# Patch-embedding transformer with retention, linear attention and mixture-of-experts layers

A Trainium2 kernel in raw Bass, and a series of changes to it. Each change is traced through the code, then its result is given.

After setup blocks that load and fold the weights, `nc.Fori(0, ITERS)` runs eight iterations, each with two rounds of two image groups of `NB` = 2 images. The tensor, scalar and vector engines each walk the merged list `ORDER` and issue their own operations; waits use per-group semaphores, with `at` giving the count that each semaphore has at the start of the operation's layer. Each group has its own four PSUM banks and SBUF buffers. `G.keys` and `G.arena` are two tensors at one place: images, linear-attention keys and `G.p` use the arena, and the split tower keys use `G.keys`. The Pool engine clears that region between uses and counts its memsets in `zeroed`, on which the key writers wait.

## The inputs

The reference program's inputs, by name, type and shape:

~~~text
x: float32 [64, 3, 224, 224]
cls_tok: float32 [1, 1, 128]
L0_tok_conv_w: float32 [768, 128]
L0_tok_conv_b: float32 [128]
L0_tok_cls_token: float32 [1, 1, 128]
L0_tok_pos_embed: float32 [1, 197, 128]
L0_tok_ln1_w: float32 [4, 128]
L0_tok_ln1_b: float32 [4, 128]
L0_tok_qkv_w: float32 [4, 128, 384]
L0_tok_qkv_b: float32 [4, 384]
L0_tok_proj_w: float32 [4, 128, 128]
L0_tok_proj_b: float32 [4, 128]
L0_tok_ln2_w: float32 [4, 128]
L0_tok_ln2_b: float32 [4, 128]
L0_tok_fc1_w: float32 [4, 128, 256]
L0_tok_fc1_b: float32 [4, 256]
L0_tok_fc2_w: float32 [4, 256, 128]
L0_tok_fc2_b: float32 [4, 128]
L0_tok_norm_w: float32 [128]
L0_tok_norm_b: float32 [128]
L0_attn_Wq: float32 [128, 128]
L0_attn_Wk: float32 [128, 128]
L0_attn_Wv: float32 [128, 128]
L0_ffn_Wg: float32 [128, 8]
L0_ffn_W1: float32 [8, 128, 512]
L0_ffn_b1: float32 [8, 512]
L0_ffn_W2: float32 [8, 512, 128]
L0_ffn_b2: float32 [8, 128]
L0_ffn_ln_g: float32 [128]
L0_ffn_ln_b: float32 [128]
L0_ffn_out_g: float32 [128]
L0_ffn_out_b: float32 [128]
L1_attn_basis: float32 [128, 128]
L1_attn_shared_q_w: float32 [128, 128]
L1_attn_shared_k_w: float32 [128, 128]
L1_attn_v_coeffs: float32 [128, 128]
L1_attn_o_coeffs: float32 [128, 128]
L1_attn_decay_logits: float32 [4]
L1_attn_out_scale: float32 []
L1_ffn_gate_w: float32 [128, 8]
L1_ffn_gate_b: float32 [8]
L1_ffn_w1: float32 [8, 128, 256]
L1_ffn_b1: float32 [8, 256]
L1_ffn_w2: float32 [8, 256, 128]
L1_ffn_b2: float32 [8, 128]
~~~

## The kernel

This version passes the check below. Parts that the changes do not touch are left out, as marked.

~~~python
from contextlib import ExitStack
from math import log, sqrt
import concourse.bass as bass
import numpy as np
from concourse import mybir
F32, F32R, BF16, U32 = mybir.dt.float32, mybir.dt.float32r, mybir.dt.bfloat16, mybir.dt.uint32
ALU = mybir.AluOpType
ACT = mybir.ActivationFunctionType
X = mybir.AxisListType.X
BATCH, CH, IMG, PATCH, D = 64, 3, 224, 16, 128
GRID = IMG // PATCH
DEPTH, HEADS, HD, MLP = 4, 8, 16, 256
TOK = GRID * GRID + 2
TT = TOK // 2
NB = 2
NG = 2
NC = NB * TOK
U = 2 * NB
ROUNDS = 2
ITERS = BATCH // (NB * NG * ROUNDS)
E = 8
F0, F1 = 512 // D, 256 // D
HALF = PATCH // 2
XW = IMG - HALF
CK = 2 * CH * PATCH
EPS = 1e-5
TINY = 1e-24
LIFT = 2.0 ** 20
RING = 6
LH = 4
TW = 3 * TT
VEC = {}
# ... lines 33 to 40 left out
NV = _at
# ... lines 42 to 65 left out
LONG, SHORT, LOW = 0.67, 0.34, 0.09
WIDE_A, READ_A, WIDE_V = 0.47, 0.38, 0.48
def normalized(add, after, square=True):
    if square:
        after = add("act", "square", 0, WIDE_A, after)
    return add("dve", "scale", 0, WIDE_V, add("act", "rstd", 0, 0.99, add("pe", "stat", 0, LONG, after)))
def centered(add, after):
    after = add("act", "center_read", 0, 0.76, add("pe", "center", 0, LONG, after))
    return normalized(add, after, square=False)
def conv_ops(add, last, n):
    for b in range(NB):
        last = add("dve", "conv_h", b, 0.4, add("pe", "conv", b, 2.7, last))
    return last
def qkv_ops(add, last, n):
# ... lines 80 to 83 left out
    v = add("act", "v_read", 0, 0.48, vp)
    k += [add("act", "k_read", h, WIDE_A, prod[2 + h // 4]) for h in range(4, HEADS)]
    qb = [add("dve", "q_split", i, 0.95, q[i]) for i in range(2)]
    low = [add("dve", "k_low", h, 0.54, k[h]) for h in range(HEADS)]
    ends, mx = [], []
    for h in range(HEADS):
        free = [v] if h == 0 else [low[-1]] if h == 1 else [mx[h - 4 // NB]]
        p = add("pe", "smax", h, 0.36, k[h], qb[h // 4], *free)
        mx.append(add("dve", "max", h, 0.88, p))
    mt = add("dve", "max_parts", 0, 0.31, mx[-1])
    rows = add("pe", "max_rows", 0, 0.35, mt)
    return [add("dve", "q_shift", g, 0.54, rows) for g in range(2)][1]
def attn_ops(add, last, n):
    e, av, oread, dn = [], [], [], []
    K = HEADS * NB
    for k in range(K):
        st = add("pe", "st", k, 4 * LOW, last, *e[k - 2:k - 1] if k >= 2 else [])
        e.append(add("act", "exp", k, READ_A, st, *([av[(k - RING) // 4]] if k >= RING else [])))
        if k >= 5 and k % 4 == 1:
            av.append(add("pe", "av", (k - 5) // 4, 0.82, e[k - 2]))
        if k == 4 * NB + 3:
            oread.append(add("act", "o_read", 0, READ_A, av[NB - 1]))
        if k == 4 * NB + 5:
            dn.append(add("pe", "headsum", 0, LONG, oread[0]))
        if k == 4 * NB + 7:
            r = add("act", "rsum", 0, 0.9, dn[0])
            on0 = add("dve", "o_scale", 0, WIDE_V, r)
    av.append(add("pe", "av", 2 * NB - 1, 0.82, e[-1]))
    oread.append(add("act", "o_read", 1, READ_A, av[-1]))
    p0 = add("pe", "proj", 0, LONG, on0, e[-2])
    dn.append(add("pe", "headsum", 1, LONG, oread[1]))
    r = add("act", "rsum", 1, 0.9, dn[1])
    on1 = add("dve", "o_scale", 1, WIDE_V, r)
    p1 = add("pe", "proj", 1, LONG, on1)
    return add("dve", "proj_add", 0, 0.55, p1)
# ... lines 119 to 157 left out
def moe_ops(add, last, n):
# ... lines 159 to 165 left out
    def bank_free():
        return ring[-2:-1]
# ... lines 168 to 185 left out
        cb.append(add("act", "spread_read", e, READ_A, c, *([term[e - 2]] if e >= 2 else [])))
        ring.append(cb[-1])
    fill_down(E * ft - 2)
    fill_down(E * ft - 1)
    return term[-1]
def signals(kind, n):
    ln = {"sq": 1, "stat_psum": 1, "log": 1, "rstd": 1, "z": 1}
    ft = F0 if n == 0 else F1
    return {
        "conv": {"conv_psum": NB, "h": NB + 1, "zeroed": 6},
        "ln_h": ln,
        "ln_z": ln,
        "ln_full": ln | {"cen_psum": 1, "cen": 1},
        "qkv": {"qk_psum": 4, "q": 2, "q_high": 2, "q_parts": 2, "k": HEADS, "k_low": HEADS, "v_psum": 1, "v": 1,
                "smax_psum": HEADS, "max": HEADS, "mt_hi": 1, "mt": 1, "mrow_psum": 2, "q_aug": 2},
        "attn": {"st_psum": HEADS * NB, "exp": HEADS * NB, "av_psum": 2 * NB, "o": 2, "sum_psum": 2, "log": 2,
                 "rsum": 2, "o_norm": 2, "proj_psum": 1, "h": 1},
        "mlp": {"fc1_psum": 2, "hid": 2, "fc2_psum": 1, "h": 1},
        "tower_out": {"affine": 1, "h": 1, "zeroed": 1},
        "retention": {"qk_psum": 2, "q": 2, "q_bf": 2, "v_psum": 1, "v": 1, "smax_psum": NB, "max": NB, "mt_hi": 1,
                      "mt": 1, "st_psum": NB, "exp": NB, "av_psum": 1, "sum_psum": 1, "log": 1, "rsum": 1,
                      "o_norm": 1, "h": 1},
        "linear": {"qk_psum": 2, "sq": 2, "stat_psum": 2, "floor": 2, "log": 2, "rstd": 2, "q": 1, "k": LH,
                   "v_psum": 1, "v": 1, "st_psum": LH * NB, "decayed": LH * NB, "av_psum": NB, "o": 1, "proj_psum": 1,
                   "h": 1},
        "moe": {"gate_psum": 1, "logit": 1, "top": U, "topi": U, "gap": 1, "egap": 1, "g": 9, "mid": 1, "parts": 1,
                "gateT_psum": 1, "gateT": 1, "up_psum": E * (ft + 1), "up_read": E * (ft + 1), "down": E * ft,
                "term": E, "acc": E - 1},
        "moe0_out": {"s": 1, "sq": 1, "stat_psum": 1, "log": 1, "rstd": 1, "z": 1, "affine": 1, "h": 1},
        "moe1_out": {"h": 1, "out_psum": 1, "out_sb": 1},
    }[kind]
# ... lines 217 to 221 left out
        def add(engine, name, i, us, *follows):
            ops.append((engine, name, i, us, [f for f in follows if f is not None], kind, n, rnd, begins))
            return len(ops) - 1
# ... lines 225 to 251 left out
TABLES = {"rstd": "log", "exp": "log", "rsum": "log", "rnorm": "log", "gap_exp": "log", "gelu": "gelu", "hid_tanh": "tanh"}
HANDOVER = {("pe", "act"): 0.2, ("pe", "dve"): 0.2, ("act", "pe"): 0.28, ("dve", "pe"): 0.28, ("act", "dve"): 0.15,
            ("dve", "act"): 0.15, ("dve", "dve"): 0.13, ("act", "act"): 0.05, ("pe", "pe"): 0.0}
YIELD = 0.2
AHEAD = 12.0
# ... lines 257 to 286 left out
def tower_kernel(nc, x, conv_w, pos_t, vecs, w_qk, w_v, w_v_pad, w_p, w_fc1, w_fc2, w_ret, w_lin, coef, gates, gate_b,
                 decay_logits, m0_w1, m0_w2, m1_w1, m1_w2, consts, out):
    OPS, NAMES = stream()
    ORDER = merged(OPS)
    with ExitStack() as ctx:
        def sb(name, shape, dt=F32):
            return ctx.enter_context(nc.sbuf_tensor(name, shape, dt))
        def sem(name):
            return ctx.enter_context(nc.semaphore(name))
# ... lines 296 to 326 left out
        def v(name, k=0, n=1):
            return vec[:, VEC[name][0] + k:VEC[name][0] + k + n]
        KW = HEADS * NC
        groups = []
        for g in range(NG):
            G = Group()
            groups.append(G)
            t = "AB"[g]
            place = -(-nc.sbuf_base // 32) * 32
            G.keys = sb(f"keys{t}", [D, 2 * KW], F32R)
            G.arena = nc.alloc_sbuf_tensor_at(f"arena{t}", [D, 2 * KW], F32, offset=place)
            G.k_high, G.k_low = (G.keys[:, i * KW:(i + 1) * KW].rearrange("p (h n) -> p h n", h=HEADS) for i in range(2))
            assert NB * GRID * XW <= 2 * KW
            G.x = G.arena[:, 0:NB * GRID * XW].rearrange("p (b y w) -> p b y w", b=NB, y=GRID)
            G.k = G.arena[:, 0:KW].rearrange("p (h n) -> p h n", h=HEADS)
            G.p = G.arena[:, KW:2 * KW].rearrange("p (s n) -> p s n", s=HEADS)
            G.q_parts = sb(f"q_parts{t}", [D, 4, NC], F32R)
            G.q = sb(f"q{t}", [D, 2, NC])
            G.cb = G.q
            G.o = G.q
            G.q_bf = sb(f"q_bf{t}", [D, 2, NC], BF16)
            G.acc = G.q_bf[:, :, :].rearrange("p g n -> p (g n)").bitcast(F32)
            G.h = sb(f"h{t}", [D, NC])
            G.z = sb(f"z{t}", [D, NC])
# ... lines 351 to 364 left out
            G.ps = ctx.enter_context(nc.psum_tensor(f"ps{t}", [D, 4, 512], F32))
# ... lines 366 to 377 left out
        XWAIT = NB * 2 * CH * 16
# ... lines 379 to 390 left out
        with nc.Block() as block:
            @block.sync
            def _(sp):
                n = 0
                for half in range(2):
                    src = conv_w.rearrange("(k h j) d -> h k j d", h=2, j=HALF)[half]
                    sp.dma_start(cw[half * CK // 2:(half + 1) * CK // 2], src).then_inc(s_load, 16)
                for dst, src in ((vec[:, :], vecs), (wqk[:, :, :, :], w_qk), (wv[:, :, :], w_v), (st_wvp, w_v_pad),
                                 (wp[:, :, :, :], w_p), (fc1[:, :, :], w_fc1), (fc2[:, :, :, :], w_fc2),
                                 (wret[:, :, :], w_ret), (wlin[:, :, :], w_lin), (st_coef, coef), (wg[:, :, :], gates),
                                 (gb[:, 1, :], gate_b), (st_dl[:, 0], decay_logits),
                                 (w1[0][:, :, :], m0_w1), (w2[0][:, :, :], m0_w2), (w1[1][:, :, :], m1_w1),
                                 (w2[1][:, :, :], m1_w2), (ident[:, :], consts["ident"]),
                                 (center[:, :], consts["center"]), (meanm[:, :], consts["mean"]),
                                 (ones[:, :], consts["ones"]), (headsum[:, :], consts["headsum"]),
                                 (st_expert, consts["expert"]), (st_mqk, consts["mask_qk"]),
                                 (st_mkq, consts["mask_kq"]), (key_decay[:, :], consts["key_decay"]),
                                 (st_steps, consts["steps"]), (st_future, consts["future"]),
                                 (iota[:, :], consts["iota"]), (halves[:, :], consts["halves"]), (st_pos[:, 1:TOK], pos_t)):
                    sp.dma_start(dst, src).then_inc(s_load, 16)
                    n += 1
                load_images(sp, groups[0], 0)
                sp.wait_ge(s_load, 16 * (n + 2))
                sp.wait_ge(groups[0].x_in, XWAIT)
            @block.gpsimd
            def _(pool):
                for G in groups:
                    pool.memset(G.va[:, :, :, :], 0.0)
                    pool.memset(G.mt[:, :, :, :], 0.0)
                    pool.memset(G.cc[:, :, :], 0.0)
                pool.memset(eps[:, 0:1], EPS)
                pool.memset(eps[:, 1:2], 0.5 * log(LIFT)).then_inc(s_const, 1)
                pool.wait_ge(s_const, 1)
        with nc.Block() as block:
            @block.vector
            def _(dve):
                for G in groups:
                    dve.memset(G.va[:, :, :, HD:HD + 1], 1.0).then_inc(s_const, 1)
                dve.wait_ge(s_const, 3)
                for G in groups:
                    for b in range(NB):
                        dve.memset(G.va[0:1, 2 * b, :, :], 0.0)
                dve.tensor_copy(identb[:, :], ident[:, :])
                dve.tensor_copy(expertb[:, :, :], st_expert)
                dve.tensor_copy(mask_qk[:, :, :], st_mqk)
                dve.tensor_copy(mask_kq[:, :, :], st_mkq)
                for w, n, at in ((cw[:, :, :], HALF, 0), (wp[:, :, :, :].rearrange("p l g d -> p (l g) d"), 2 * DEPTH, 8),
                                 (fc2[:, :, :, :].rearrange("p l g d -> p (l g) d"), 2 * DEPTH, 16),
                                 (w2[0][:, :, :], E * F0, 24)):
                    k = w.shape[0]
                    dve.tensor_reduce(st_mean[0:k, at:at + n], w, X, ALU.add).then_inc(s_fold, 1)
                dve.wait_ge(s_fold, 4)
                dve.tensor_scalar(st_mean[:, 8:56], st_mean[:, 8:56], 1.0 / D, None, ALU.mult)
                dve.tensor_scalar(st_mean[0:CK, 0:8], st_mean[0:CK, 0:8], 1.0 / D, None, ALU.mult).then_inc(s_fold, 1)
                dve.wait_ge(s_fold, 5)
                for w, n, at in ((cw[:, :, :], HALF, 0), (wp[:, :, :, :].rearrange("p l g d -> p (l g) d"), 2 * DEPTH, 8),
                                 (fc2[:, :, :, :].rearrange("p l g d -> p (l g) d"), 2 * DEPTH, 16),
                                 (w2[0][:, :, :], E * F0, 24)):
                    k = w.shape[0]
                    dve.tensor_tensor(w, w, st_mean[0:k, at:at + n].unsqueeze(2).to_broadcast([k, n, D]), ALU.subtract)
                dve.tensor_scalar(st_pos[:, 2:TOK], st_pos[:, 2:TOK], v("conv_b"), None, ALU.add)
                dve.tensor_tensor(st_pos[:, 1:2], st_pos[:, 1:2], v("cls_in"), ALU.add)
                dve.memset(st_pos[:, 0:1], 0.0).then_inc(s_fold, 1)
                dve.wait_ge(s_fold, 6)
            @block.scalar
            def _(act):
                act.preload_act_table_set("natural_log_exp_and_others")
                act.activation(st_dl[:, 1], st_dl[:, 0], ACT.Exp, scale=-1.0).then_inc(s_ps, 1)
                act.wait_ge(s_ps, 1)
                act.activation(st_dl[:, 2], st_dl[:, 1], ACT.Ln, bias=ones[0:TT, 0:1]).then_inc(s_ps, 1)
                act.wait_ge(s_ps, 2)
                act.activation(st_dl[:, 1], st_dl[:, 2], ACT.Copy, scale=-1.0).then_inc(s_ps, 1)
                act.wait_ge(s_ps, 3)
                for h in range(LH):
                    act.activation(decay[:, h, :], st_steps, ACT.Exp, scale=st_dl[:, 1, h:h + 1]).then_inc(s_ps, 1)
                act.wait_ge(s_ps, 3 + LH)
        with nc.Block() as block:
            @block.tensor
            def _(pe):
                col = 0
                for l in range(DEPTH):
                    for g in range(4):
                        pe.matmul(psA[:, 0, col:col + 1], wqk[:, l, g, :], v("ln1_b", l), start=True, stop=True)
                        col += 1
                for l in range(DEPTH):
                    for g in range(2):
                        pe.matmul(psA[:, 0, col:col + 1], st_wvp[:, l, g, :], v("ln1_b", l), start=True, stop=True)
                        col += 1
                for l in range(DEPTH):
                    for f in range(2):
                        pe.matmul(psA[:, 0, col:col + 1], fc1[:, l, f * D:(f + 1) * D], v("ln2_b", l), start=True, stop=True)
                        col += 1
                for f in range(E * F0):
                    pe.matmul(psA[:, 0, col:col + 1], w1[0][:, f, :], v("ln_b"), start=True, stop=True)
                    col += 1
                pe.matmul(psA[:, 1, 0:TOK], center[:, :], st_pos, start=True, stop=True)
                pe.matmul(psA[0:TT, 2, 0:E], v("ln_b").to_broadcast([D, TT]), wg[:, 0, :], start=True, stop=True)
                pe.matmul(psA[:, 3, 0:E], center[:, :], v("m0_b2", 0, E), start=True, stop=True)
                pe.matmul(psB[:, 0, 0:DEPTH], center[:, :], v("fc2_b", 0, DEPTH), start=True, stop=True)
                pe.matmul(psB[:, 1, 0:D], st_coef[:, 0, :], st_coef[:, 1, :], start=True, stop=True)
                pe.matmul(psB[:, 2, 0:D], st_coef[:, 2, :], st_coef[:, 0, :], start=True, stop=True).then_inc(s_ps, 1)
                pe.wait_ge(s_ps, 4 + LH)
            @block.vector
            def _(dve):
                for h in range(LH):
                    last = dve.tensor_tensor(decay[:, h, :], decay[:, h, :], st_future, ALU.mult)
                last.then_inc(s_fold, 1)
                dve.wait_ge(s_fold, 7)
        with nc.Block() as block:
            @block.vector
            def _(dve):
                n = 4 * DEPTH
                dve.tensor_tensor(v("qk_b", 0, n), v("qk_b", 0, n), psA[:, 0, 0:n], ALU.add)
                dve.tensor_tensor(st_vb, v("v_b", 0, 2 * DEPTH), psA[:, 0, n:n + 2 * DEPTH], ALU.add)
                n += 2 * DEPTH
                dve.tensor_tensor(v("fc1_b", 0, 2 * DEPTH), v("fc1_b", 0, 2 * DEPTH), psA[:, 0, n:n + 2 * DEPTH], ALU.add)
                n += 2 * DEPTH
                dve.tensor_tensor(v("m0_b1", 0, E * F0), v("m0_b1", 0, E * F0), psA[:, 0, n:n + E * F0], ALU.add)
                dve.tensor_copy(posb[:, :], psA[:, 1, 0:TOK])
                dve.tensor_copy(gb[:, 0, :], psA[0:TT, 2, 0:E])
                dve.tensor_copy(v("m0_b2", 0, E), psA[:, 3, 0:E])
                dve.tensor_copy(v("fc2_b", 0, DEPTH), psB[:, 0, 0:DEPTH])
                dve.tensor_copy(wvb[:, :], psB[:, 1, 0:D])
                dve.tensor_scalar(wob[:, :], psB[:, 2, 0:D], v("out_scale"), None, ALU.mult)
                for l in range(DEPTH):
                    dve.tensor_scalar(wqk[:, l, :, :], wqk[:, l, :, :], v("ln1_w", l), None, ALU.mult)
                    dve.tensor_scalar(wv[:, l, :], wv[:, l, :], v("ln1_w", l), None, ALU.mult)
                    dve.tensor_scalar(fc1[:, l, :], fc1[:, l, :], v("ln2_w", l), None, ALU.mult)
                dve.tensor_scalar(wg[:, 0, :], wg[:, 0, :], v("ln_g"), None, ALU.mult)
                dve.tensor_scalar(w1[0][:, :, :], w1[0][:, :, :], v("ln_g"), None, ALU.mult).then_inc(s_fold, 1)
                dve.wait_ge(s_fold, 8)
        with nc.Block() as block:
            @block.tensor
            def _(pe):
                for l in range(DEPTH):
                    o = psA[:, 0, l:l + 1]
                    pe.matmul(o, wp[:, l, 0, :], st_vb[:, 2 * l:2 * l + 1], start=True, stop=False)
                    pe.matmul(o, wp[:, l, 1, :], st_vb[:, 2 * l + 1:2 * l + 2], start=False, stop=False)
                    last = pe.matmul(o, center[:, :], v("proj_b", l), start=False, stop=True)
                last.then_inc(s_ps, 1)
                pe.wait_ge(s_ps, 5 + LH)
        with nc.Block() as block:
            @block.vector
            def _(dve):
                dve.tensor_copy(v("proj_b", 0, DEPTH), psA[:, 0, 0:DEPTH]).then_inc(s_fold, 1)
                dve.wait_ge(s_fold, 9)
            @block.sync
            def _(sp):
                load_images(sp, groups[1], 1)
                sp.wait_ge(groups[1].x_in, XWAIT)
        with nc.Block() as block:
            @block.gpsimd
            def _(pool):
                for G in groups:
                    pool.sem_clear(G.x_in)
        def wait(eng, sem_, count):
            if count > 0:
                eng.wait_ge(sem_, count)
        def real(ap):
            return ap.rearrange("p (b n) -> p b n", b=NB)[:, :, 1:TOK]
        def bank(G, k):
            return G.ps[:, k, 0:NC]
        with nc.Fori(0, ITERS) as it:
            with nc.Block() as block:
                @block.tensor
                def _(pe):
                    for g, (engine, op, i, _, _, kind, n, rnd, counts) in ORDER:
                        if engine != "pe":
                            continue
                        G, S = groups[g], groups[g].s
# ... lines 561 to 563 left out
                        if op == "conv":
# ... lines 565 to 567 left out
                            for j in range(HALF):
                                mm = pe.matmul(G.ps[:, i, 0:GRID * GRID], cw[:, j, :],
                                               G.x[0:CK, i, :, j:j + PATCH * (GRID - 1) + 1:PATCH],
                                               start=(j == 0), stop=(j == HALF - 1))
                            mm.then_inc(S["conv_psum"], 1)
                        elif op == "stat":
                            pe.wait_ge(S["sq"], at["sq"] + 1)
                            pe.matmul(bank(G, 0), meanm[:, :], G.sq, start=True, stop=True).then_inc(S["stat_psum"], 1)
                        elif op == "center":
                            pe.wait_ge(S["h"], at["h"])
# ... lines 578 to 592 left out
                        elif op == "smax" and kind == "qkv":
# ... lines 594 to 596 left out
                            if (i + 1) * NB > 2:
                                pe.wait_ge(S["k"], at["k"] + HEADS)
                                pe.wait_ge(S["k_low"], at["k_low"] + HEADS)
                            if i * NB >= 4:
                                pe.wait_ge(S["max"], at["max"] + i - 4 // NB + 1)
# ... lines 602 to 643 left out
                        elif op == "proj" and kind == "attn":
                            pe.wait_ge(S["exp"], at["exp"] + HEADS * NB)
                            pe.wait_ge(S["o_norm"], at["o_norm"] + i + 1)
                            mm = pe.matmul(bank(G, 0), wp[:, n, i, :], G.o[:, i, :], start=(i == 0), stop=(i == 1))
                            if i == 1:
# ... lines 649 to 689 left out
                        elif op == "norm":
                            pe.wait_ge(S["sq"], at["sq"] + i + 1)
                            if i == 1:
                                pe.wait_ge(S["floor"], at["floor"] + 1)
                            pe.matmul(bank(G, 3), ones[:, :], G.sq, start=True, stop=True).then_inc(S["stat_psum"], 1)
                        elif op == "st" and kind == "linear":
                            b, h = divmod(i, LH)
                            pe.wait_ge(S["q"], at["q"] + 1)
                            pe.wait_ge(S["k"], at["k"] + LH)
                            if i >= 2:
                                pe.wait_ge(S["decayed"], at["decayed"] + i - 1)
# ... lines 701 to 705 left out
                        elif op == "av" and kind == "linear":
                            pe.wait_ge(S["v"], at["v"] + 1)
                            pe.wait_ge(S["decayed"], at["decayed"] + LH * (i + 1))
                            for kt in range(2):
                                for j in range(LH):
# ... lines 711 to 759 left out
                def _(act):
                    table = None
                    for g, (engine, op, i, _, _, kind, n, rnd, counts) in ORDER:
                        if engine != "act":
                            continue
                        G, S = groups[g], groups[g].s
# ... lines 766 to 771 left out
                        if op == "square":
# ... lines 773 to 776 left out
                            if kind == "moe0_out":
                                act.wait_ge(S["s"], at["s"] + 1)
                            act.activation(G.sq, (G.h if kind == "ln_h" else G.z)[:, :], ACT.Square).then_inc(S["sq"], 1)
                        elif op == "center_read":
                            act.wait_ge(S["cen_psum"], at["cen_psum"] + 1)
                            act.activation(G.u, bank(G, 1), ACT.Copy).then_inc(S["cen"], 1)
                            act.activation(G.sq, bank(G, 1), ACT.Square).then_inc(S["sq"], 1)
                        elif op == "rstd":
                            act.wait_ge(S["stat_psum"], at["stat_psum"] + 1)
# ... lines 786 to 788 left out
                        elif op == "q_read":
                            act.wait_ge(S["qk_psum"], at["qk_psum"] + i + 1)
                            if kind == "qkv":
                                act.activation(G.q[:, i, :], bank(G, i), ACT.Identity, bias=v("qk_b", 4 * n + i))\
                                    .then_inc(S["q"], 1)
                            else:
                                act.activation(G.q[:, i, :], bank(G, i), ACT.Copy).then_inc(S["q"], 1)
                        elif op == "k_read":
                            if n == 0 and i == 0:
                                act.wait_ge(S["zeroed"], at["zeroed"] - 5)
                            r = slice(32 * (i % 4), 32 * (i % 4) + 32)
                            act.wait_ge(S["qk_psum"], at["qk_psum"] + 3 + i // 4)
                            act.activation(real(G.k_high[r, i, :]), real(bank(G, 2 + i // 4)[r]), ACT.Identity,
                                           bias=v("qk_b", 4 * n + 2 + i // 4)[r]).then_inc(S["k"], 1)
                        elif op == "v_read":
                            act.wait_ge(S["v_psum"], at["v_psum"] + 1)
                            if kind == "qkv":
                                act.activation(G.va[:, :, :, 0:HD].rearrange("p u h d -> p (u h) d"),
                                               G.ps[0:TT, 0, 0:U * D].rearrange("p (uh d) -> p uh d", d=HD), ACT.Copy)\
# ... lines 808 to 839 left out
                        elif op == "rsum" and kind == "retention":
                            act.wait_ge(S["sum_psum"], at["sum_psum"] + 1)
                            act.activation(bank(G, 1), bank(G, 1), ACT.Ln).then_inc(S["log"], 1)
                            act.wait_ge(S["log"], at["log"] + 1)
                            act.activation(G.sq, bank(G, 1), ACT.Exp, scale=-1.0).then_inc(S["rsum"], 1)
                        elif op == "qk_square":
                            act.wait_ge(S["qk_psum"], at["qk_psum"] + i + 1)
                            act.wait_ge(S["stat_psum"], at["stat_psum"] + i)
                            act.activation(G.sq, bank(G, i), ACT.Square).then_inc(S["sq"], 1)
                        elif op == "rnorm":
                            t = G.p[:, 4 + i, 0:NC]
# ... lines 851 to 877 left out
                        elif op == "affine":
                            act.wait_ge(S["z"], at["z"] + 1)
                            act.activation(G.sq, G.z[:, :], ACT.Identity, bias=v("out_b"), scale=v("out_g"))\
                                .then_inc(S["affine"], 1)
                        elif op == "out_read":
                            act.wait_ge(S["out_psum"], at["out_psum"] + 1)
# ... lines 884 to 892 left out
                def _(dve):
                    for g, (engine, op, i, _, _, kind, n, rnd, counts) in ORDER:
                        if engine != "dve":
                            continue
                        G, S = groups[g], groups[g].s
                        at = {name: counts.get(name, 0) for name in NAMES}
                        ft = F0 if n == 0 else F1
                        if op == "conv_h":
                            hv = G.h[:, :].rearrange("p (b n) -> p b n", b=NB)
                            if i == 0:
                                wait(dve, S["out_psum"], at["out_psum"])
                                dve.tensor_copy(hv[:, :, 0:2], posb[:, 0:2].unsqueeze(1).to_broadcast([D, NB, 2]))\
                                    .then_inc(S["h"], 1)
                            dve.wait_ge(S["conv_psum"], at["conv_psum"] + i + 1)
                            dve.tensor_tensor(hv[:, i, 2:TOK], G.ps[:, i, 0:GRID * GRID], posb[:, 2:TOK], ALU.add)\
                                .then_inc(S["h"], 1)
                        elif op == "scale":
                            src, dst = {"ln_h": (G.h, G.z), "ln_z": (G.z, G.u), "ln_full": (G.u, G.z),
                                        "moe0_out": (G.z, G.z)}[kind]
                            dve.wait_ge(S["rstd"], at["rstd"] + 1)
                            dve.tensor_tensor(dst[:, :], src[:, :], bank(G, 0), ALU.mult).then_inc(S["z"], 1)
                        elif op == "q_round":
                            dve.wait_ge(S["q"], at["q"] + i + 1)
                            dve.tensor_copy(G.q_bf[:, i, :], G.q[:, i, :]).then_inc(S["q_bf"], 1)
                        elif op == "q_split":
                            high, both = G.q_parts[:, 2 + i, :], G.q_parts[:, i, :]
                            dve.wait_ge(S["q"], at["q"] + i + 1)
                            dve.tensor_copy(high, G.q[:, i, :]).then_inc(S["q_high"], 1)
                            dve.wait_ge(S["q_high"], at["q_high"] + i + 1)
                            dve.scalar_tensor_tensor(out=both, in0=high.bitcast(F32), scalar=halves[:, 0:1],
                                                     in1=G.q[:, i, :], op0=ALU.mult, op1=ALU.add)\
                                .then_inc(S["q_parts"], 1)
                        elif op == "k_low":
                            r = slice(32 * (i % 4), 32 * (i % 4) + HD)
                            if n == 0 and i == 0:
                                dve.wait_ge(S["zeroed"], at["zeroed"])
                            dve.wait_ge(S["k"], at["k"] + i + 1)
                            dve.scalar_tensor_tensor(out=real(G.k_low[r, i, :]), in0=real(bank(G, 2 + i // 4)[r]),
                                                     scalar=v("qk_b", 4 * n + 2 + i // 4)[r],
                                                     in1=real(G.k_high[r, i, :]).bitcast(F32), op0=ALU.add,
                                                     op1=ALU.subtract).then_inc(S["k_low"], 1)
                        elif op == "max" and kind == "qkv":
                            dve.wait_ge(S["smax_psum"], at["smax_psum"] + i + 1)
                            b0 = (i * NB) % 4
                            src = G.ps[0:TT, b0:b0 + NB, 0:2 * TOK].rearrange("p b (t n) -> p b t n", t=2)[:, :, :, 1:TOK]
                            dve.tensor_reduce(G.negm[:, i], src, X, ALU.max, negate=True).then_inc(S["max"], 1)
                        elif op == "max_parts":
                            if kind == "qkv":
                                dve.wait_ge(S["max"], at["max"] + HEADS)
                                src = G.negm[:, :, :, :].rearrange("p (g j) b t -> p (b t) g j", g=2)
                                hi, lo = (G.mt[:, :, :, 16 + k::32] for k in range(2))
# ... lines 944 to 950 left out
                        elif op == "q_shift":
                            dve.wait_ge(S["mrow_psum"], at["mrow_psum"] + i + 1)
                            dve.scalar_tensor_tensor(out=G.q_parts[:, 2 + i, :], in0=G.q[:, i, :], scalar=halves[:, 1:2],
                                                     in1=bank(G, i), op0=ALU.mult, op1=ALU.add).then_inc(S["q_aug"], 1)
                        elif op == "o_scale" and kind == "attn":
                            dve.wait_ge(S["rsum"], at["rsum"] + i + 1)
                            dve.tensor_tensor(G.o[:, i, :], G.o[:, i, :], bank(G, 2 + i), ALU.mult).then_inc(S["o_norm"], 1)
                        elif op in ("proj_add", "fc2_add") and kind in ("attn", "mlp"):
                            made, src, bias = ("proj_psum", bank(G, 0), "proj_b") if kind == "attn" else \
                                ("fc2_psum", bank(G, 2), "fc2_b")
                            dve.wait_ge(S[made], at[made] + 1)
                            dve.scalar_tensor_tensor(out=real(G.h[:, :]), in0=real(src), scalar=v(bias, n),
                                                     in1=real(G.h[:, :]), op0=ALU.add, op1=ALU.add).then_inc(S["h"], 1)
                        elif op == "tower_out":
                            dve.wait_ge(S["z"], at["z"])
                            dve.tensor_scalar(G.h[:, :], G.z[:, :], v("norm_w"), v("norm_b"), ALU.mult, ALU.add)\
                                .then_inc(S["affine"], 1)
                            dve.wait_ge(S["affine"], at["affine"] + 1)
                            hv = G.h[:, :].rearrange("p (b n) -> p b n", b=NB)
                            dve.tensor_copy(hv[:, :, 0:1], v("cls_out").unsqueeze(1).to_broadcast([D, NB, 1]))\
                                .then_inc(S["h"], 1)
                        elif op == "max" and kind == "retention":
                            dve.wait_ge(S["smax_psum"], at["smax_psum"] + i + 1)
                            dve.tensor_reduce(G.negm[:, 0, i], G.ps[0:TT, i, 0:2 * TOK].rearrange("p (t n) -> p t n", t=2),
                                              X, ALU.max, negate=True).then_inc(S["max"], 1)
                        elif op == "o_scale" and kind == "retention":
                            dve.wait_ge(S["rsum"], at["rsum"] + 1)
                            dve.wait_ge(S["av_psum"], at["av_psum"] + 1)
                            dve.tensor_tensor(G.z[:, :], bank(G, 0), G.sq, ALU.mult).then_inc(S["o_norm"], 1)
                            dve.wait_ge(S["o_norm"], at["o_norm"] + 1)
                            dve.tensor_tensor(G.h[:, :], G.h[:, :], G.z[:, :], ALU.add).then_inc(S["h"], 1)
                        elif op == "top":
                            L, mx = G.lg[:, 0], G.lg[:, 1]
                            dve.wait_ge(S["gate_psum"], at["gate_psum"] + 1)
                            dve.tensor_tensor(L, G.ps[0:TT, 3, 0:U * E].rearrange("p (u e) -> p u e", u=U),
                                              gb[:, n, :].unsqueeze(1).to_broadcast([TT, U, E]), ALU.add)\
                                .then_inc(S["logit"], 1)
                            dve.wait_ge(S["logit"], at["logit"] + 1)
# ... lines 989 to 995 left out
                        elif op == "gates":
                            done = [0]
                            def link(ins):
                                done[0] += 1
                                ins.then_inc(S["g"], 1)
                                dve.wait_ge(S["g"], at["g"] + done[0])
                            gt, c1, c2, r1, r2 = (G.lg[:, k] for k in range(2, 7))
                            egap, total, wa, wb = (G.sc[:, k, :, 0:1] for k in range(1, 5))
# ... lines 1004 to 1017 left out
                            link(dve.tensor_tensor(r2, gt, p1, ALU.subtract))
                            dve.tensor_copy(p2, r2).then_inc(S["mid"], 1)
                            dve.wait_ge(S["mid"], at["mid"] + 1)
                            dve.tensor_tensor(p3, r2, p2, ALU.subtract).then_inc(S["parts"], 1)
                        elif op == "term":
                            dve.wait_ge(S["down"], at["down"] + (i + 1) * ft)
                            dve.wait_ge(S["up_read"], at["up_read"] + (i + 1) * (ft + 1))
                            if i > 1:
                                dve.wait_ge(S["acc"], at["acc"] + i - 1)
                            dve.scalar_tensor_tensor(out=G.acc if i == 0 else G.sq, in0=bank(G, 2 + i % 2),
                                                     scalar=v("m0_b2" if n == 0 else "m1_b2", i), in1=G.cb[:, i % 2, :],
                                                     op0=ALU.add, op1=ALU.mult).then_inc(S["term"], 1)
                        elif op == "acc":
                            dve.wait_ge(S["term"], at["term"] + i + 1)
                            dve.tensor_tensor(G.acc, G.acc, G.sq, ALU.add).then_inc(S["acc"], 1)
                        elif op == "sum_z":
                            dve.wait_ge(S["acc"], at["acc"])
                            dve.tensor_tensor(G.z[:, :], G.z[:, :], G.acc, ALU.add).then_inc(S["s"], 1)
                        elif op == "out_add" and kind == "moe0_out":
                            dve.wait_ge(S["affine"], at["affine"] + 1)
                            dve.tensor_tensor(G.h[:, :], G.h[:, :], G.sq, ALU.add).then_inc(S["h"], 1)
                        elif op == "floor":
                            dve.wait_ge(S["stat_psum"], at["stat_psum"] + i + 1)
                            dve.tensor_scalar(G.p[:, 4 + i, 0:NC], bank(G, 3), TINY, LIFT, ALU.max, ALU.mult)\
                                .then_inc(S["floor"], 1)
                        elif op == "q_scale":
                            dve.wait_ge(S["rstd"], at["rstd"] + 1)
                            dve.tensor_tensor(G.q[:, 0, :], bank(G, 0), G.p[:, 4, 0:NC], ALU.mult).then_inc(S["q"], 1)
                        elif op == "k_scale":
                            dve.wait_ge(S["rstd"], at["rstd"] + 2)
                            dve.wait_ge(S["zeroed"], at["zeroed"])
                            for h in range(LH):
                                r = slice(32 * h, 32 * h + 32)
                                dve.tensor_tensor(G.k[r, h, :], bank(G, 1)[r], G.p[r, 5, 0:NC], ALU.mult).then_inc(S["k"], 1)
                        elif op == "decay":
                            b, h = divmod(i, LH)
                            dve.wait_ge(S["st_psum"], at["st_psum"] + i + 1)
                            if b > 0:
                                dve.wait_ge(S["av_psum"], at["av_psum"] + b)
                            for kt in range(2):
                                c = TT - kt * TT
                                dx = dve.tensor_tensor(G.p[0:TT, h, kt * TOK:(kt + 1) * TOK],
                                                       G.ps[0:TT, i % 2, kt * TOK:(kt + 1) * TOK],
                                                       decay[:, h, c:c + TOK], ALU.mult)
                            dx.then_inc(S["decayed"], 1)
                        elif op == "proj_add":
                            dve.wait_ge(S["proj_psum"], at["proj_psum"] + 1)
                            dve.tensor_tensor(G.h[:, :], G.h[:, :], bank(G, 3), ALU.add).then_inc(S["h"], 1)
                        elif op == "out_add":
                            dve.wait_ge(S["acc"], at["acc"])
                            dve.tensor_tensor(G.h[:, :], G.h[:, :], G.acc, ALU.add).then_inc(S["h"], 1)
                        else:
                            raise ValueError(op)
                @block.gpsimd
                def _(pool):
                    conv = [c for _, op, i, _, _, kind, _, _, c in OPS if op == "conv" and i == 0]
                    blocks = [c for _, op, i, _, _, kind, _, _, c in OPS if op == "tower_out"]
                    for rnd in range(ROUNDS):
                        for G in groups:
                            done = conv[rnd].get("zeroed", 0)
                            pool.wait_ge(G.s["conv_psum"], NB * (rnd + 1))
                            high, low = (G.keys[:, i * KW:(i + 1) * KW].bitcast(F32) for i in range(2))
                            pool.memset(high, 0.0).then_inc(G.s["zeroed"], 1)
                            pool.memset(low, 0.0).then_inc(G.s["zeroed"], 1)
                            low = low.rearrange("p (t j b n) -> p t j b n", t=2, j=4, b=NB)
                            for j in range(4):
                                pool.wait_ge(G.s["zeroed"], done + 2 + j)
                                pool.memset(low[32 * j:32 * j + 32, :, j, :, 1:TOK], 1.0).then_inc(G.s["zeroed"], 1)
                            pool.wait_ge(G.s["zeroed"], done + 6)
                        for G in groups:
                            pool.wait_ge(G.s["z"], blocks[rnd]["z"])
                            pool.memset(G.k[:, 0:LH, :], 0.0).then_inc(G.s["zeroed"], 1)
                @block.sync
                def _(sp):
                    through = [counts["h"] for _, op, _, _, _, kind, n, _, counts in OPS if op == "gate" and n == 1]
                    for rnd in range(ROUNDS):
                        for g, G in enumerate(groups):
                            sp.wait_ge(G.s["h"], through[rnd])
                            load_images(sp, G, (it * (NG * ROUNDS) + (rnd + 1) * NG + g) % (BATCH // NB))
                    for G in groups:
                        sp.wait_ge(G.x_in, XWAIT * ROUNDS)
                        sp.wait_ge(G.out_done, 16 * ROUNDS)
            with nc.Block() as block:
                @block.gpsimd
                def _(pool):
                    for G in groups:
                        pool.sem_clear(range(G.x_in.num, G.out_done.num + 1))
# ... lines 1105 to 1149 left out
def kernel(**inputs):
# ... lines 1151 to 1155 left out
    for name, a in (*data.items(), *(("c_" + k, c) for k, c in consts.items())):
        arrays["in_" + name] = a
        args[name] = nc.dram_tensor("in_" + name, a.shape, mybir.dt.from_np(a.dtype), kind="ExternalInput").ap()
    out = nc.dram_tensor("out_0", (BATCH, TOK, D), F32, kind="ExternalOutput").ap()
# ... lines 1160 to 1163 left out
~~~

## The check

Each version is built for the chip and then run in the instruction-level simulator with its race detector on. The run must end, and the outputs must be finite and agree with the reference within bounds. A version can fail by a data race (a PSUM bank conflict among them), a semaphore race, a deadlock, NaN or inf, wrong values, a read of memory that it has not written, or a refusal by the build. The simulator fills memory that was never written with NaN and refuses most reads of bytes that still belong to an earlier tile.

## Change 1, to the kernel above

~~~diff
--- before.py
+++ after.py
@@ -92,7 +92,7 @@
         mx.append(add("dve", "max", h, 0.88, p))
     mt = add("dve", "max_parts", 0, 0.31, mx[-1])
     rows = add("pe", "max_rows", 0, 0.35, mt)
-    return [add("dve", "q_shift", g, 0.54, rows) for g in range(2)][1]
+    return [add("dve", "q_shift", g, WIDE_V, rows) for g in range(2)][1]
 def attn_ops(add, last, n):
     e, av, oread, dn = [], [], [], []
     K = HEADS * NB
@@ -192,7 +192,7 @@
     ln = {"sq": 1, "stat_psum": 1, "log": 1, "rstd": 1, "z": 1}
     ft = F0 if n == 0 else F1
     return {
-        "conv": {"conv_psum": NB, "h": NB + 1, "zeroed": 6},
+        "conv": {"conv_psum": NB, "h": NB + 1, "zeroed": 1 + HEADS},
         "ln_h": ln,
         "ln_z": ln,
         "ln_full": ln | {"cen_psum": 1, "cen": 1},
@@ -201,7 +201,7 @@
         "attn": {"st_psum": HEADS * NB, "exp": HEADS * NB, "av_psum": 2 * NB, "o": 2, "sum_psum": 2, "log": 2,
                  "rsum": 2, "o_norm": 2, "proj_psum": 1, "h": 1},
         "mlp": {"fc1_psum": 2, "hid": 2, "fc2_psum": 1, "h": 1},
-        "tower_out": {"affine": 1, "h": 1, "zeroed": 1},
+        "tower_out": {"affine": 1, "h": 1},
         "retention": {"qk_psum": 2, "q": 2, "q_bf": 2, "v_psum": 1, "v": 1, "smax_psum": NB, "max": NB, "mt_hi": 1,
                       "mt": 1, "st_psum": NB, "exp": NB, "av_psum": 1, "sum_psum": 1, "log": 1, "rsum": 1,
                       "o_norm": 1, "h": 1},
@@ -333,9 +333,9 @@
             groups.append(G)
             t = "AB"[g]
             place = -(-nc.sbuf_base // 32) * 32
-            G.keys = sb(f"keys{t}", [D, 2 * KW], F32R)
+            keys = sb(f"keys{t}", [D, 2 * KW], F32R)
             G.arena = nc.alloc_sbuf_tensor_at(f"arena{t}", [D, 2 * KW], F32, offset=place)
-            G.k_high, G.k_low = (G.keys[:, i * KW:(i + 1) * KW].rearrange("p (h n) -> p h n", h=HEADS) for i in range(2))
+            G.k_high, G.k_low = (keys[:, i * KW:(i + 1) * KW].rearrange("p (h n) -> p h n", h=HEADS) for i in range(2))
             assert NB * GRID * XW <= 2 * KW
             G.x = G.arena[:, 0:NB * GRID * XW].rearrange("p (b y w) -> p b y w", b=NB, y=GRID)
             G.k = G.arena[:, 0:KW].rearrange("p (h n) -> p h n", h=HEADS)
@@ -795,7 +795,7 @@
                                 act.activation(G.q[:, i, :], bank(G, i), ACT.Copy).then_inc(S["q"], 1)
                         elif op == "k_read":
                             if n == 0 and i == 0:
-                                act.wait_ge(S["zeroed"], at["zeroed"] - 5)
+                                act.wait_ge(S["zeroed"], at["zeroed"])
                             r = slice(32 * (i % 4), 32 * (i % 4) + 32)
                             act.wait_ge(S["qk_psum"], at["qk_psum"] + 3 + i // 4)
                             act.activation(real(G.k_high[r, i, :]), real(bank(G, 2 + i // 4)[r]), ACT.Identity,
@@ -924,8 +924,6 @@
                                 .then_inc(S["q_parts"], 1)
                         elif op == "k_low":
                             r = slice(32 * (i % 4), 32 * (i % 4) + HD)
-                            if n == 0 and i == 0:
-                                dve.wait_ge(S["zeroed"], at["zeroed"])
                             dve.wait_ge(S["k"], at["k"] + i + 1)
                             dve.scalar_tensor_tensor(out=real(G.k_low[r, i, :]), in0=real(bank(G, 2 + i // 4)[r]),
                                                      scalar=v("qk_b", 4 * n + 2 + i // 4)[r],
@@ -1045,7 +1043,6 @@
                             dve.tensor_tensor(G.q[:, 0, :], bank(G, 0), G.p[:, 4, 0:NC], ALU.mult).then_inc(S["q"], 1)
                         elif op == "k_scale":
                             dve.wait_ge(S["rstd"], at["rstd"] + 2)
-                            dve.wait_ge(S["zeroed"], at["zeroed"])
                             for h in range(LH):
                                 r = slice(32 * h, 32 * h + 32)
                                 dve.tensor_tensor(G.k[r, h, :], bank(G, 1)[r], G.p[r, 5, 0:NC], ALU.mult).then_inc(S["k"], 1)
@@ -1070,23 +1067,15 @@
                             raise ValueError(op)
                 @block.gpsimd
                 def _(pool):
-                    conv = [c for _, op, i, _, _, kind, _, _, c in OPS if op == "conv" and i == 0]
-                    blocks = [c for _, op, i, _, _, kind, _, _, c in OPS if op == "tower_out"]
                     for rnd in range(ROUNDS):
                         for G in groups:
-                            done = conv[rnd].get("zeroed", 0)
                             pool.wait_ge(G.s["conv_psum"], NB * (rnd + 1))
-                            high, low = (G.keys[:, i * KW:(i + 1) * KW].bitcast(F32) for i in range(2))
-                            pool.memset(high, 0.0).then_inc(G.s["zeroed"], 1)
-                            pool.memset(low, 0.0).then_inc(G.s["zeroed"], 1)
-                            low = low.rearrange("p (t j b n) -> p t j b n", t=2, j=4, b=NB)
-                            for j in range(4):
-                                pool.wait_ge(G.s["zeroed"], done + 2 + j)
-                                pool.memset(low[32 * j:32 * j + 32, :, j, :, 1:TOK], 1.0).then_inc(G.s["zeroed"], 1)
-                            pool.wait_ge(G.s["zeroed"], done + 6)
-                        for G in groups:
-                            pool.wait_ge(G.s["z"], blocks[rnd]["z"])
-                            pool.memset(G.k[:, 0:LH, :], 0.0).then_inc(G.s["zeroed"], 1)
+                            pool.memset(G.arena[:, :], 0.0).then_inc(G.s["zeroed"], 1)
+                            for h in range(HEADS):
+                                pool.wait_ge(G.s["zeroed"], (1 + HEADS) * rnd + 1 + h)
+                                r = slice(32 * (h % 4), 32 * (h % 4) + 32)
+                                pool.memset(real(G.p[r, h, :]), 1.0).then_inc(G.s["zeroed"], 1)
+                            pool.wait_ge(G.s["zeroed"], (1 + HEADS) * (rnd + 1))
                 @block.sync
                 def _(sp):
                     through = [counts["h"] for _, op, _, _, _, kind, n, _, counts in OPS if op == "gate" and n == 1]
~~~

The keys region is now cleared through `G.arena` and given its ones head by head through `G.p`, and the `G.k` clear after the tower and two `zeroed` waits are removed. Two things are to be checked: whether `G.k` rows outside each head's band are zero when linear `st` reads them, and whether `k_read`'s `zeroed` wait, through `k`, orders every memset before `k_low`.

The memset of `G.arena[:, :]` zeroes all `2 * KW` columns. For heads 0 to 3, `k_read` writes rows `32 * (i % 4)` and `k_scale` later writes rows `32 * h` of the same head, so the bands coincide and neither writer touches the rows outside them. `conv` declares 9, the pool increments 1 + 8 times a round, and `k_read` of head 0 waits for 9, then 18. In each round every `k_read` increment of `k` follows that wait, so `k_low` follows all memsets.

What decides is the tensor that wrote each byte. `keys` and `G.arena` share one place, and all nine memsets write through `G.arena` or its view `G.p`. `k_read` takes back for `keys` only 32 rows per head, columns `1:TOK`; `k_low` takes back 16. The zeros outside the bands and the ones in the other 16 rows still belong to the arena.

The score matmuls, `smax` and later `st`, contract over the `keys` views and meet those bytes, so the simulator refuses the read. A chip would find the right zeros and ones there; only the simulator's rule is broken.

Verdict: it reads memory that it has not written, or goes out of bounds.

Result: the version read memory that it had not written, or went out of bounds.

~~~text
RuntimeError: Attempt to read data for sbuf tensor keysA (id: 39) accessed memory that's potentially conflicting with
  - arenaA_49 (line 337, 
~~~

## Change 2, to the kernel above

~~~diff
--- before.py
+++ after.py
@@ -92,7 +92,7 @@
         mx.append(add("dve", "max", h, 0.88, p))
     mt = add("dve", "max_parts", 0, 0.31, mx[-1])
     rows = add("pe", "max_rows", 0, 0.35, mt)
-    return [add("dve", "q_shift", g, 0.54, rows) for g in range(2)][1]
+    return [add("dve", "q_shift", g, WIDE_V, rows) for g in range(2)][1]
 def attn_ops(add, last, n):
     e, av, oread, dn = [], [], [], []
     K = HEADS * NB
@@ -192,7 +192,7 @@
     ln = {"sq": 1, "stat_psum": 1, "log": 1, "rstd": 1, "z": 1}
     ft = F0 if n == 0 else F1
     return {
-        "conv": {"conv_psum": NB, "h": NB + 1, "zeroed": 6},
+        "conv": {"conv_psum": NB, "h": NB + 1, "zeroed": 1 + HEADS},
         "ln_h": ln,
         "ln_z": ln,
         "ln_full": ln | {"cen_psum": 1, "cen": 1},
@@ -795,7 +795,7 @@
                                 act.activation(G.q[:, i, :], bank(G, i), ACT.Copy).then_inc(S["q"], 1)
                         elif op == "k_read":
                             if n == 0 and i == 0:
-                                act.wait_ge(S["zeroed"], at["zeroed"] - 5)
+                                act.wait_ge(S["zeroed"], at["zeroed"])
                             r = slice(32 * (i % 4), 32 * (i % 4) + 32)
                             act.wait_ge(S["qk_psum"], at["qk_psum"] + 3 + i // 4)
                             act.activation(real(G.k_high[r, i, :]), real(bank(G, 2 + i // 4)[r]), ACT.Identity,
@@ -924,8 +924,6 @@
                                 .then_inc(S["q_parts"], 1)
                         elif op == "k_low":
                             r = slice(32 * (i % 4), 32 * (i % 4) + HD)
-                            if n == 0 and i == 0:
-                                dve.wait_ge(S["zeroed"], at["zeroed"])
                             dve.wait_ge(S["k"], at["k"] + i + 1)
                             dve.scalar_tensor_tensor(out=real(G.k_low[r, i, :]), in0=real(bank(G, 2 + i // 4)[r]),
                                                      scalar=v("qk_b", 4 * n + 2 + i // 4)[r],
@@ -1076,14 +1074,12 @@
                         for G in groups:
                             done = conv[rnd].get("zeroed", 0)
                             pool.wait_ge(G.s["conv_psum"], NB * (rnd + 1))
-                            high, low = (G.keys[:, i * KW:(i + 1) * KW].bitcast(F32) for i in range(2))
-                            pool.memset(high, 0.0).then_inc(G.s["zeroed"], 1)
-                            pool.memset(low, 0.0).then_inc(G.s["zeroed"], 1)
-                            low = low.rearrange("p (t j b n) -> p t j b n", t=2, j=4, b=NB)
-                            for j in range(4):
-                                pool.wait_ge(G.s["zeroed"], done + 2 + j)
-                                pool.memset(low[32 * j:32 * j + 32, :, j, :, 1:TOK], 1.0).then_inc(G.s["zeroed"], 1)
-                            pool.wait_ge(G.s["zeroed"], done + 6)
+                            pool.memset(G.keys[:, :].bitcast(F32), 0.0).then_inc(G.s["zeroed"], 1)
+                            for h in range(HEADS):
+                                pool.wait_ge(G.s["zeroed"], done + 1 + h)
+                                r = slice(32 * (h % 4), 32 * (h % 4) + 32)
+                                pool.memset(real(G.k_low[r, h, :].bitcast(F32)), 1.0).then_inc(G.s["zeroed"], 1)
+                            pool.wait_ge(G.s["zeroed"], done + 1 + HEADS)
                         for G in groups:
                             pool.wait_ge(G.s["z"], blocks[rnd]["z"])
                             pool.memset(G.k[:, 0:LH, :], 0.0).then_inc(G.s["zeroed"], 1)
~~~

One memset now clears all of `G.keys`, eight per-head memsets write the ones, and, of the two writers of the tower keys, `k_read` alone waits on `zeroed`, for the whole set. Two things are to be checked: whether the `zeroed` totals in `signals` match the pool's increments in both rounds, `tower_out` included, and whether `k_low`'s wait on `k` alone places its writes after the last memset of `G.k_low`.

`signals` gives `conv` 1 + HEADS = 9 and `tower_out` 1, ten per round. The pool increments once for `G.keys`, eight times for the heads and once for `G.k[:, 0:LH, :]`, also ten. `done` is 0, then 10, so the waits `done + 1 + h` run 1 to 8 and 11 to 18, each naming the memset just issued, and the closing wait is 9, then 19. `k_scale` waits for 10, then 20, which is the `G.k` clear. The totals agree in both rounds.

`k_read` of layer 0, head 0, waits for 9 or 19, past the last ones memset. The Trainium skill's PSUM page states that ScalarE's queue is strict FIFO, so every `k` increment of that layer lies behind this wait. `k_low` needs `at["k"] + i + 1`, at least one of those increments, so its 16 rows of `G.k_low` are written after all nine memsets.

The eight memsets cover rows `32 * (h % 4)`, columns `1:TOK` of head h, the same elements as the former `t`, `j` view. `WIDE_V` alters the time estimate of `q_shift`, which can shift the merged order but changes no wait or count.

Verdict: it passes the check.

Result: the version passed the check.

## Change 3, on top of change 2

~~~diff
--- before.py
+++ after.py
@@ -192,7 +192,7 @@
     ln = {"sq": 1, "stat_psum": 1, "log": 1, "rstd": 1, "z": 1}
     ft = F0 if n == 0 else F1
     return {
-        "conv": {"conv_psum": NB, "h": NB + 1, "zeroed": 1 + HEADS},
+        "conv": {"conv_psum": NB, "h": NB + 1, "zeroed": 2},
         "ln_h": ln,
         "ln_z": ln,
         "ln_full": ln | {"cen_psum": 1, "cen": 1},
~~~

The `zeroed` total that `signals` declares for `conv` goes from `1 + HEADS` to 2, while the pool's memsets and their increments stay as they are. Two things are to be checked: whether `k_read`'s wait for `at["zeroed"]` covers every memset of `G.keys` and `G.k_low`, and whether second-round waits built on `done`, and `k_scale`'s wait, match the value `zeroed` has actually reached.

In round 0, `conv` now contributes 2, so `k_read` of layer 0, head 0, waits for `zeroed` at 2. The pool still increments nine times before the `G.k` clear: first for `G.keys`, second for the ones of h = 0, third for h = 1, and so on. The `G.k_high` writes are covered by the first increment, and `k_low` for i = 0 by the second.

`k_low` for i = 1 waits for `k` at 2, which carries nothing beyond `zeroed` at 2. It writes rows 32 to 47 of head 1 in `G.k_low`, columns `1:TOK`. The memset for h = 1 writes rows 32 to 63 of the same columns; it waits for `done + 1 + h` = 2 itself, so it is released together with `k_read`. No line orders these two writes, and a late memset would leave 1.0 in place of the low parts.

The second place is faulty too. `k_scale` waits for 3 although the `G.k` clear is the tenth increment, and round 1 starts from `done` = 3 with ten already counted. Both come after layer 0 of round 0, so head 1's unordered writes to `G.keys` are met first.

Verdict: it fails with a data race.

Result: the version failed with a data race.

~~~text
RaceCondition: Single-core race (core 0)
WRITE(keysA) without proper synchronization with prior op WRITE(keysA) which is Pool instruction #15, but this WRITE is only synchronized with Pool instructions through #14.
Prior Instruction I-10940 :  PL Memset wait:S[zeroed_A]>=2 out=[dt.float32@keysA_set+206317:[[6336, 32], [198, 2], [1, 197]]] mode=Const constant=1065353216  update:S[zeroed_A]++1
[cut]
~~~
